# Graph layer: neighbour means, linear attention and a gated two-expert network

A Trainium2 kernel in raw Bass, and a series of changes to it. Each change is traced through the code, then its result is given.

The kernel normalises `x` in quads of 512 rows through two alternating buffers: DVE computes the statistics, ACT writes `xnb`, and PE turns it and accumulates key products. ACT and Pool split the scaled rows into two fp16 parts in `xp`, and SP stores them in `xn_table`. Alongside, the edge lists are loaded, converted and transposed. A later loop over blocks of 256 rows gathers messages from that table, sums them with one-hot matmuls, mixes in the attention result and normalises again, after which the expert layers run. Each engine runs its own program, and named semaphores order the work between engines and DMAs.

## The inputs

The reference program's inputs, by name, type and shape:

~~~text
x: float32 [12500, 256]
src: int32 [212500]
dst: int32 [212500]
edge_weight: float32 [212500]
L0_gnn_W_l: float32 [256, 256]
L0_gnn_b_l: float32 [256]
L0_gnn_W_r: float32 [256, 256]
L0_mix_wq: float32 [256, 256]
L0_mix_bq: float32 [256]
L0_mix_wk: float32 [256, 256]
L0_mix_bk: float32 [256]
L0_mix_wv: float32 [256, 256]
L0_mix_bv: float32 [256]
L0_mix_wo: float32 [256, 256]
L0_mix_bo: float32 [256]
L0_ffn_Wr: float32 [256, 8]
L0_ffn_br: float32 [8]
L0_ffn_W1: float32 [8, 256, 512]
L0_ffn_b1: float32 [8, 512]
L0_ffn_W2: float32 [8, 512, 256]
L0_ffn_b2: float32 [8, 256]
L0_ffn_gamma: float32 [256]
L0_ffn_beta: float32 [256]
~~~

## The kernel

This version passes the check below. Parts that the changes do not touch are left out, as marked.

~~~python
import math
from contextlib import ExitStack
import concourse.bass as bass
from concourse import mybir
F32 = mybir.dt.float32
F16 = mybir.dt.float16
F32R = mybir.dt.float32r
I32 = mybir.dt.int32
ALU = mybir.AluOpType
ACT = mybir.ActivationFunctionType
AX = mybir.AxisListType
P = 128
EPS = 1e-5
def wait(eng, sem, value):
    if not (isinstance(value, int) and value <= 0):
        eng.wait_ge(sem, value)
def build_layer(nc, x, src, dst, W_l, b_l, W_r, wq, bq, wk, bk, wv, bv, wo, bo,
                Wr, br, W1, b1, W2, b2, gamma, beta, out):
    N, D = x.shape
    E = src.shape[0]
    NE, _, F = W1.shape
    C = D // P
    HD = D // 8
    FC = F // P
    NF = 2 * FC
    QT = 4
    QR = QT * P
    NQ = N // QR
    TAIL = N - NQ * QR
    TAILS = [min(P, TAIL - P * s) for s in range(math.ceil(TAIL / P))]
    BN = 2 * P
    NB = math.ceil(N / BN)
    ET = math.ceil(E / P)
    TB = 34
    LAST = ET - (NB - 1) * TB
    NCH = math.ceil(ET / P)
    TCOLS = NB * TB
    BATCH = [(0, 4), (4, 8), (8, 12), (12, 17), (17, 21), (21, 25), (25, 29), (29, 34)]
    NBT = len(BATCH)
    SLOTS = TB // 2
    PARTS = 2
    XS = 2048.0
    RING = 12992
    WIN = P
    LO = [15 * (k // 2) + 7 * (k % 2) - 60 for k in range(TB)]
    CAP = float(math.ceil(N * 1.25 / NE))
    GW = D + 4
    GT = math.ceil(N / P)
    assert TAIL > 0 and len(TAILS) == 2 and NQ % 2 == 0 and NB % 2 == 1 and BN * (NB - 1) == NQ * QR
    xn_table = nc.dram_tensor("xn_table", (N, PARTS * D), F16).ap()
    y_rows = nc.dram_tensor("y_rows", (N, D), F32).ap()
    x1_rows = nc.dram_tensor("x1_rows", (N, D), F32).ap()
    sum_rows = nc.dram_tensor("sum_rows", ((GT + 1) * P, GW), F32).ap()
    with ExitStack() as ctx:
        def sb(name, shape, dtype=F32):
            return ctx.enter_context(nc.sbuf_tensor(name, shape, dtype))
        def sem(name):
            return ctx.enter_context(nc.semaphore(name))
        YT = NB * C * BN - (BN - TAIL)
        yT = sb("yT", [P, YT])
        with nc.sbuf_tensor("mats", [P, 6 * C * D], F32) as mats, nc.sbuf_tensor("edges", [P, 2 * TCOLS], F32) as edges, \
                nc.sbuf_tensor("ring", [P, RING], F32) as ring:
# ... lines 63 to 67 left out
        HS = 4
        PART_WORDS = 2 * C * F + NF * D + 4 * C * QR + 2 * HS * QR
# ... lines 70 to 91 left out
        def mat(n):
            return mats[:, n * C * D:(n + 1) * C * D].rearrange("p (c d) -> p c d", c=C)
# ... lines 94 to 97 left out
        def early(n, whole="yT"):
            at[whole] += n
            return (yT if whole == "yT" else ring)[:, at[whole] - n:at[whole]]
        KXW = D + 1
# ... lines 102 to 148 left out
        def w1(v):
            return v.rearrange("p (e c f) -> p e c f", e=2, c=C)
        def w2(v):
            return v.rearrange("p (f d) -> p f d", d=D)
# ... lines 153 to 165 left out
        b2_b = ohh[:, 0:4 * D].bitcast(F32).rearrange("p (e d) -> p e d", e=2)
        b2a = ohh[:, 4 * D:6 * D].bitcast(F32)
        b2m = ohh[:, 6 * D:8 * D].bitcast(F32)
        y_in = [work[:, u * QT * D:(u + 1) * QT * D].rearrange("p (s d) -> p s d", d=D) for u in range(2)]
        x1_in = [work[:, (2 + u) * QT * D:(3 + u) * QT * D].rearrange("p (s d) -> p s d", d=D) for u in range(2)]
        pa = ctx.enter_context(nc.psum_tensor("pa", [P, 2, 512], F32))
        pc = ctx.enter_context(nc.psum_tensor("pc", [P, 2, 512], F32))
        pd = ctx.enter_context(nc.psum_tensor("pd", [P, 4, 512], F32))
        names = """waits_taken iota_set iota_float mask_step wk_loaded consts_set ident_set raw_padded raw_loaded raw_float raw_turned raw_taken
            flag_a flag_b flag_sum flag_added flag_set w_loaded wlr_turned wlr_taken bias1_set
            x_loaded0 x_loaded1 p1_bn p1_mv p1_rstd p1_stats xs_made hi_made lo_made xn_ready xn_stored0 xn_stored1 xt_turned xt_made
            k_made kb_made ek_made phi_made kx_done kx_taken kxT_made kxT_taken kv_made kv_taken m_made m_taken
            idx_ready gathered0 gathered1 gathered2 gathered3 gathered4 gathered5
            gathered6 gathered7 oh_ready batch_used agg_done agg_taken
            xr_loaded xn2_ready xt2_turned xt2_ready q_made eq_made phq_made nrm_made nrm_eps nrm_rec qhat_made
            cnt_max cnt_rec r0_made r0b_made o_made g1_made x1a_made x1_made d_bn d_mv d_rstd d_stats
            y_made yt_turned yt_ready x1_stored y_stored
            route_step route_exp logits_made ysum_made mean_made picked gates_made gates_spread gates_taken
            w1_loaded0 w1_loaded1 w2_loaded0 w2_loaded1 b2_loaded w1_hi_made w1_split w2_hi_made w2_split yh_made yl_made hh_made hl_made
# ... lines 185 to 190 left out
        def quad_rows(table, q):
            return table[bass.ds(q * QR, QR), :].rearrange("(s p) d -> p s d", p=P)
        def quad_io(eng, table, tile, q, signal, store):
            if isinstance(q, int) and q == NQ:
                pairs = [(tile[0:n, t, :], table[q * QR + t * P:q * QR + t * P + n, :]) for t, n in enumerate(TAILS)]
            else:
                pairs = [(tile[:, :, :], quad_rows(table, q))]
            for a, b in pairs:
                (eng.dma_start(b, a) if store else eng.dma_start(a, b)).then_inc(signal, 16)
        def quad_dmas(q, u):
            if isinstance(q, int) and q == NQ:
                return 16 * (NQ // 2 + len(TAILS))
            return (q - u) * 8 + 16
# ... lines 204 to 211 left out
        def block_dmas(d):
            return 16 * (d + len(TAILS)) if isinstance(d, int) and d == NB - 1 else 16 * (d + 1)
        def over_quads(eng, body, peeled=2, after=None):
            def single(q):
                body(q, q % 2)
                if after:
                    after(q)
            for q in range(peeled):
                single(q)
            with eng.Fori(peeled // 2, NQ // 2 - 1) as i:
                body(2 * i, 0)
                body(2 * i + 1, 1)
            for q in range(NQ - 2, NQ + 1):
                single(q)
        LISTS = 6
# ... lines 227 to 234 left out
        def batch_tiles(b, q):
            k0, k1 = BATCH[q]
            return range(k0, min(k1, LAST) if isinstance(b, int) and b == NB - 1 else k1)
# ... lines 238 to 242 left out
        def is_int(v, n):
            return isinstance(v, int) and v == n
        def whole(q):
            return [(slice(t, t + 1), n) for t, n in enumerate(TAILS)] if is_int(q, NQ) else [(slice(0, QT), P)]
        minus1 = sb("minus1", [P, 1])
        nv, nh, ny = sb("nv", [P, QT]), sb("nh", [P, QT]), sb("ny", [P, QT])
        NEWTON = 3
        RSQRT_STEPS = 3 + 3 * NEWTON
        (R_LG, R_E1, R_RW, R_E2, R_W, R_T, R_W2, R_IO, R_MX1, R_S1, R_MX2, R_S2, R_M, R_I, R_G, R_U) = range(16)
        ROUTE_EXP = (3, 7, 21)
        W_LOADS = 16 * 13
        NG = math.ceil(NCH / 4)
        def hbank(f):
            return (pa if f % 4 < 2 else pc)[:, f % 2, :]
        def y_quad(part, q):
            at = q * 2 * C * BN
            if is_int(q, NQ):
                return [(part[:, c, 0:TAIL], yT[:, at + c * BN:at + c * BN + TAIL]) for c in range(C)]
            return [(part.rearrange("p c (b t) -> p b c t", b=2),
                     yT[:, bass.ds(at, 2 * C * BN)].rearrange("p (b c t) -> p b c t", b=2, c=C))]
        def l2_chunks(q, f):
            return (NF - 1) * q + f + 1 if f >= 0 else (NF - 1) * (q - 1) + NF + f + 1
        def bc(v, n):
            return v.unsqueeze(1).to_broadcast([P, n, v.shape[1]])
        def pair(v):
            return v.rearrange("p (a d) -> p a d", a=2)
        def if_general(eng, program):
            eng.wait_ge(s["flag_set"], 1)
            bad = eng.value_load(flag[0:1, 0:1], min_val=0, max_val=1)
            with eng.If(bad):
                if program:
                    program(eng)
                eng.wait_ge(s["g_done"], 1)
        TILE_A, TILE_B, TILE_C = LO.index(0), 25, 26
        assert LO[TILE_B] == P - 1 and LO[TILE_C] > P - 1 and TILE_C < min(LAST, TB)
        SPLITS = 2 * PARTS - 1
        general_sp = None
        def general_pool(pool):
# ... lines 281 to 284 left out
            with pool.Fori(0, GT + 1) as t:
                pool.dma_start(sum_rows[bass.ds(t * P, P), :], zeros[:, :]).then_inc(s["g_zeroed"], 16)
            pool.wait_ge(s["g_zeroed"], 16 * (GT + 1))
            with pool.Fori(0, ET) as t:
# ... lines 289 to 299 left out
            with pool.Fori(0, GT - 1) as t:
                pool.dma_start(g_back, sum_rows[bass.ds(t * P, P), :]).then_inc(s["g_back_loaded"], 16)
                pool.wait_ge(s["g_split"], SPLITS * (t + 1))
                pool.dma_start(xn_table[bass.ds(t * P, P), :], g_out).then_inc(s["g_mean_stored"], 16)
                pool.wait_ge(s["g_mean_stored"], 16 * t + 16)
            n = N - (GT - 1) * P
# ... lines 306 to 311 left out
        def general_pe(pe):
            with pe.Fori(0, ET) as t:
# ... lines 314 to 316 left out
                pe.wait_ge(s["g_row_made"], t + 1)
                nc.tensor.matmul(pa[:, 1, 0:GW], g_same, g_row, start=True, stop=True).then_inc(s["g_summed"], 1)
        def general_dve(dve):
            V = nc.vector
# ... lines 321 to 326 left out
            with dve.Fori(0, ET) as t:
                V.tensor_tensor(g_dst, rel[:, bass.ds(t, 1)], offs[:, bass.ds(t, 1)], ALU.add)
                V.tensor_copy(g_src, idx[:, bass.ds(t, 1)]).then_inc(s["g_src_set"], 1)
                dve.wait_ge(s["g_src_set"], t + 1)
                V.tensor_copy(g_dsts, g_dst.to_broadcast([P, P])).then_inc(s["g_dsts_made"], 1)
# ... lines 332 to 340 left out
                dve.wait_ge(s["g_tests"], t + 1)
                V.tensor_reduce(g_dup, g_before, AX.X, ALU.max).then_inc(s["g_dup_made"], 1)
                dve.wait_ge(s["g_dup_made"], t + 1)
                V.tensor_tensor(g_dup2, g_dup, g_pad, ALU.max).then_inc(s["g_dup2_made"], 1)
                dve.wait_ge(s["g_dup2_made"], t + 1)
                V.scalar_tensor_tensor(out=g_to, in0=g_gap, scalar=g_dup2, in1=g_dst, op0=ALU.mult, op1=ALU.add)\
# ... lines 347 to 350 left out
            with dve.Fori(0, GT) as t:
                dve.wait_ge(s["g_back_loaded"], 16 * t + 16)
                V.tensor_scalar(g_cnt, g_back[:, D:D + 1], 1.0, None, ALU.max).then_inc(s["g_cnt_made"], 1)
                dve.wait_ge(s["g_cnt_made"], t + 1)
                V.reciprocal(g_cnt, g_cnt).then_inc(s["g_rec_made"], 1)
# ... lines 356 to 390 left out
        def _(sp):
            def edge_list(lst):
                full, rest = (NCH - 1) * P, ET - (NCH - 1) * P
                sp.dma_start(raw[:, 0:NCH - 1, :], lst[0:full * P].rearrange("(c p e) -> p c e", p=P, e=P))\
                    .then_inc(s["raw_loaded"], 16)
                sp.dma_start(raw[0:rest - 1, NCH - 1, :], lst[full * P:(ET - 1) * P].rearrange("(p e) -> p e", e=P))\
                    .then_inc(s["raw_loaded"], 16)
                sp.dma_start(raw[rest - 1:rest, NCH - 1, 0:E - (ET - 1) * P],
                             lst[(ET - 1) * P:E].rearrange("(a e) -> a e", a=1)).then_inc(s["raw_loaded"], 16)
            quad_io(sp, x, xin[0], 0, s["x_loaded0"], False)
            quad_io(sp, x, xin[1], 1, s["x_loaded1"], False)
            sp.wait_ge(s["raw_padded"], 1)
            edge_list(dst)
            def stage1(q, u):
                sp.wait_ge(s["xn_ready"], q + 1)
                if not (isinstance(q, int) and q + 2 > NQ):
                    quad_io(sp, x, xin[u], q + 2, s[f"x_loaded{u}"], False)
                sp.wait_ge(s["lo_made"], q + 1)
                quad_io(sp, xn_table, xp[u], q, s[f"xn_stored{u}"], True)
            def lists(q):
                if q == 1:
                    sp.wait_ge(s["raw_padded"], 2)
                    edge_list(src)
            over_quads(sp, stage1, LISTS, lists)
            if_general(sp, general_sp)
            def stage3(b, u):
                if is_int(b, 0):
                    block_io(sp, x, xr, 0, s["xr_loaded"], False)
                    return
                d = b - 1
                sp.wait_ge(s["r0_made"], d + 1)
                if not is_int(b, NB):
                    block_io(sp, x, xr, b, s["xr_loaded"], False)
                sp.wait_ge(s["x1_made"], d + 1)
                block_io(sp, x1_rows, x1, d, s["x1_stored"], True)
                sp.wait_ge(s["y_made"], d + 1)
                block_io(sp, y_rows, yr, d, s["y_stored"], True)
# ... lines 428 to 458 left out
        @block.gpsimd
        def _(pool):
            pool.iota(iota_i, pattern=[[1, WIN]], base=0, channel_multiplier=0).then_inc(s["iota_set"], 1)
            pool.memset(ident[:, :], 0.0).then_inc(s["ident_set"], 1)
            pool.wait_ge(s["ident_set"], 1)
            pool.affine_select(out=ident[:, :], in_=ident[:, :], compare_op=ALU.not_equal, fill=1.0, base=0,
                               pattern=[[-1, P]], channel_multiplier=1).then_inc(s["ident_set"], 1)
            for t, m in ((wq_s, wq), (wv_s, wv), (wo_s, wo), (wraw[0], W_l), (wraw[1], W_r), (Wr_s, Wr)):
                pool.dma_start(t[:, :, :], m.rearrange("(c p) n -> p c n", p=P)).then_inc(s["w_loaded"], 16)
            for t, v in ((bl_b, b_l), (bo_b, bo), (gamma_b, gamma), (beta_b, beta)):
                pool.dma_start(t[:, :], v.partition_broadcast(P)).then_inc(s["w_loaded"], 16)
            for t, v in ((bv_r, bv), (br_r, br)):
                pool.dma_start(t[:, :], v.rearrange("(a n) -> a n", a=1)).then_inc(s["w_loaded"], 16)
            pool.dma_start(bq_c[:, :], bq.rearrange("(c p) -> p c", p=P), allow_slow_non_contiguous=True)\
                .then_inc(s["w_loaded"], 16)
            pool.iota(offs[:, :], pattern=[[BN, NB], [15, TB // 2], [7, 2]], base=LO[0], channel_multiplier=0)\
                .then_inc(s["iota_set"], 1)
            def stage1(q, u):
                pool.wait_ge(s["xn_ready"], q + 1)
                wait(pool, s["lo_made"], q)
                pool.sem_inc(s["waits_taken"], 1)
                for v, n in whole(q):
                    ins = pool.tensor_scalar(xs[0:n, v, :], xnb[u][0:n, v, 0:D], XS, None, ALU.mult)
                ins.then_inc(s["xs_made"], 1)
                pool.wait_ge(s["xs_made"], q + 1)
                pool.wait_ge(s["hi_made"], q + 1)
                for v, n in whole(q):
                    ins = pool.tensor_tensor(xp[u][0:n, v, D:2 * D], xs[0:n, v, :], xp[u][0:n, v, 0:D], ALU.subtract)
                ins.then_inc(s["lo_made"], 1)
# ... lines 488 to 491 left out
            def stage3(b, u):
                if is_int(b, NB):
                    return
                for q in range(NBT):
                    if not batch_tiles(b, q):
                        continue
                    pool.wait_ge(s["idx_ready"], NBT * b + q + 1)
                    wait(pool, s["batch_used"], NBT * (b - 1) + q + 1)
                    pool.sem_inc(s["waits_taken"], 1)
                    for k in batch_tiles(b, q):
                        pool.indirect_dma_start(
                            out=msgs[:, k, :, :].rearrange("p s d -> p (s d)"), out_offset=None, in_=xn_table[:, :],
                            in_offset=bass.IndirectOffsetOnAxis(ap=idxb[:, k:k + 1], axis=0))\
                            .then_inc(s[f"gathered{q}"], 16)
# ... lines 506 to 532 left out
        def _(act):
            def exp_keys(q, u):
                for pr in range(1 if is_int(q, NQ) else 2):
                    act.wait_ge(s["kb_made"], 2 * q + pr + 1)
                    nc.scalar.activation(ek[pr], kb1[pr], ACT.Exp, bias=minus1[:, :]).then_inc(s["ek_made"], 1)
            def normalise(q, u):
                tiles = list(enumerate(TAILS)) if is_int(q, NQ) else [(t, P) for t in range(QT)]
                act.wait_ge(s["p1_stats"], q + 1)
                if not (isinstance(q, int) and q < 2):
                    act.wait_ge(s["lo_made"], q - 1)
                    act.wait_ge(s["kx_done"], q - 1)
                for t, n in tiles:
                    col = q * QT + t
                    ins = nc.scalar.activation(xnb[u][0:n, t, 0:D], xin[u][0:n, t, :], ACT.Identity,
                                               bias=nmr_a[0:n, bass.ds(col, 1)], scale=rstd_a[0:n, bass.ds(col, 1)])
                ins.then_inc(s["xn_ready"], 1)
                act.wait_ge(s["xn_ready"], q + 1)
                if not (isinstance(q, int) and q < 2):
                    act.wait_ge(s[f"xn_stored{u}"], quad_dmas(q - 2, u))
                for v, n in whole(q):
                    ins = nc.scalar.activation(xp[u][0:n, v, 0:D], xnb[u][0:n, v, 0:D], ACT.Copy, scale=XS)
                ins.then_inc(s["hi_made"], 1)
            def take_turned(q, u):
                act.wait_ge(s["xt_turned"], q + 1)
                w = TAIL if is_int(q, NQ) else QR
                nc.scalar.activation(xTb[u][:, :, 0:w], pd[:, 0:2, 0:w], ACT.Copy).then_inc(s["xt_made"], 1)
            def stage1(q, u):
                exp_keys(q, u)
                if not is_int(q, NQ):
                    take_turned(q + 1, 1 - u)
                if not (isinstance(q, int) and q + 2 > NQ):
                    normalise(q + 2, u)
            def indices(b, q):
                ks = batch_tiles(b, q)
                if not ks:
                    return
                if not is_int(b, 0):
                    act.wait_ge(s[f"gathered{q}"], batch_gathers(b - 1, q))
                nc.scalar.activation(idxb[:, ks[0]:ks[-1] + 1], idx[:, bass.ds(b * TB + ks[0], len(ks))], ACT.Copy)\
                    .then_inc(s["idx_ready"], 1)
            def lists(q):
                if q == NQ - 1:
                    act.wait_ge(s["raw_taken"], 2 * NG)
                    for n in range(NBT):
                        indices(0, n)
            act.dma_start(wk_s[:, :, :], wk.rearrange("(c p) n -> p c n", p=P)).then_inc(s["wk_loaded"], 16)
            act.dma_start(b1k_b[:, :], bk.partition_broadcast(P)).then_inc(s["wk_loaded"], 16)
            act.wait_ge(s["consts_set"], 1)
            nc.scalar.activation(warm, minus1[:, :], ACT.Exp)
            normalise(0, 0)
            take_turned(0, 0)
            normalise(1, 1)
            over_quads(act, stage1, LISTS, lists)
            if_general(act, None)
            def stage3(b, u):
                if is_int(b, 0):
                    for q in range(NBT):
                        indices(1, q)
                    return
                d = b - 1
                tail = is_int(d, NB - 1)
                rows = list(enumerate(TAILS)) if tail else [(0, P), (1, P)]
                more = not (isinstance(b, int) and b + 1 >= NB)
                act.wait_ge(s["xr_loaded"], block_dmas(d))
                wait(act, s["r0_made"], d)
                for t, n in rows:
                    col = d * 2 + t
# ... lines 600 to 609 left out
                act.wait_ge(s["q_made"], d + 1)
                wait(act, s["qhat_made"], d)
                wait(act, s["o_made"], d)
                for c in range(C):
                    nc.scalar.activation(pq[:, c * BN:(c + 1) * BN], pd[:, 1, c * BN:(c + 1) * BN], ACT.Exp,
# ... lines 615 to 622 left out
                act.wait_ge(s["d_stats"], d + 1)
                wait(act, s["y_stored"], 16 * d)
                wait(act, s["yt_turned"], d)
                for t, n in rows:
                    ins = nc.scalar.activation(yr[0:n, t * D:(t + 1) * D], x1[0:n, t * D:(t + 1) * D], ACT.Identity,
# ... lines 628 to 654 left out
            def hidden(q, f):
                w = TAIL if is_int(q, NQ) else QR
                act.wait_ge(s["h_made"], NF * q + f + 1)
                wait(act, s["hl_made"], NF * q + f - 1)
                nc.scalar.activation(h_full[f % 2][:, 0:w], hbank(f)[:, 0:w], ACT.Gelu,
                                     bias=b1_c[:, f // FC, f % FC:f % FC + 1]).then_inc(s["h_act"], 1)
                act.wait_ge(s["h_act"], NF * q + f + 1)
                if f == HS - 1:
                    wait(act, s["o5_made"], 2 * q)
                else:
                    wait(act, s["l2_done"], l2_chunks(q, f - HS))
                nc.scalar.activation(h_hi[f % HS][:, 0:w], h_full[f % 2][:, 0:w], ACT.Copy).then_inc(s["hh_made"], 1)
            act.wait_ge(s["logits_made"], 1)
# ... lines 668 to 688 left out
        def _(pe):
            mm = nc.tensor.matmul
            def add_keys(q, u):
                tiles = list(enumerate(TAILS)) if is_int(q, NQ) else [(t, P) for t in range(QT)]
                for t, n in tiles:
                    if t % 2 == 0:
                        pe.wait_ge(s["phi_made"], 2 * q + t // 2 + 1)
                    for c in range(C):
                        ins = mm(pc[:, c, 0:KXW], phi[0:n, t, c * P:(c + 1) * P], xnb[u][0:n, t, :],
                                 start=is_int(q, 0) and t == 0, stop=is_int(q, NQ) and t == len(TAILS) - 1)
                ins.then_inc(s["kx_done"], 1)
            def stage1(q, u):
                tiles = list(enumerate(TAILS)) if is_int(q, NQ) else [(t, P) for t in range(QT)]
                pe.wait_ge(s["xn_ready"], q + 1)
                for t, n in tiles:
                    for c in range(C):
                        ins = nc.tensor.transpose(pd[:, c, t * P:t * P + n], xnb[u][0:n, t, c * P:(c + 1) * P],
                                                  ident[0:n, 0:n])
                ins.then_inc(s["xt_turned"], 1)
                if not is_int(q, 0):
                    add_keys(q - 1, 1 - u)
                else:
                    pe.wait_ge(s["wk_loaded"], 32)
                pe.wait_ge(s["xt_made"], q + 1)
                for pr in range(len(tiles) // 2):
                    for t, n in tiles[2 * pr:2 * pr + 2]:
                        for c in range(C):
                            ins = mm(pd[0:n, 2 + pr, (t % 2) * D:(t % 2 + 1) * D], xTb[u][:, c, t * P:t * P + n],
                                     wk_s[:, c, :], start=c == 0, stop=c == C - 1)
                    ins.then_inc(s["k_made"], 1)
            def turn_list(n, groups):
                pe.wait_ge(s["raw_float"], n + 1)
                for g in groups:
                    wait(pe, s["raw_taken"], NG * n + g - 1)
                    for c in range(4 * g, min(4 * g + 4, NCH)):
                        ins = nc.tensor.transpose(pa[:, g % 2, (c % 4) * P:(c % 4 + 1) * P], rawf[:, c, :],
                                                  ident[:, :])
                    ins.then_inc(s["raw_turned"], 1)
            def lists(q):
                if 1 <= q <= 4:
                    turn_list((q - 1) // 2, range(NG // 2) if q % 2 else range(NG // 2, NG))
                if q == 5:
                    pe.wait_ge(s["raw_taken"], 2 * NG)
                    pe.wait_ge(s["w_loaded"], W_LOADS)
                    for n in range(2):
                        for o in range(C):
                            for c in range(C):
                                ins = nc.tensor.transpose(pa[:, n, c * D + o * P:c * D + (o + 1) * P],
                                                          wraw[n][:, o, c * P:(c + 1) * P], ident[:, :])
                    ins.then_inc(s["wlr_turned"], 1)
                if q == NQ - 1:
                    pe.wait_ge(s["flag_sum"], 1)
                    pe.wait_ge(s["wlr_taken"], 1)
                    mm(pa[0:1, 0, 0:1], cntp[:, 0:1], ones[:, 0:1], start=True, stop=True).then_inc(s["flag_added"], 1)
            pe.wait_ge(s["ident_set"], 2)
            pe.wait_ge(s["consts_set"], 1)
# ... lines 745 to 766 left out
            def turn_xn(d):
                pe.wait_ge(s["xn2_ready"], d + 1)
                wait(pe, s["nrm_eps"], d)
                for h in range(2):
                    n = TAILS[h] if is_int(d, NB - 1) else P
# ... lines 772 to 775 left out
            def queries(d):
                pe.wait_ge(s["xt2_ready"], d + 1)
                wait(pe, s["yt_ready"], d)
                for o in range(C):
                    for c in range(C):
# ... lines 781 to 789 left out
            def products(d):
                pe.wait_ge(s["agg_taken"], d + 1)
                pe.wait_ge(s["qhat_made"], d + 1)
                wait(pe, s["x1_made"], d)
                for h in range(2):
                    t = [(aggS, wlT), (xT2, wrT)]
# ... lines 796 to 811 left out
            HOOKS = {1: turn_xn, 5: queries, 10: normalizers, 18: products, 28: turn_y}
            def stage3(b, u):
                if is_int(b, NB):
                    for k in sorted(HOOKS):
                        HOOKS[k](b - 1)
                    return
                last_block = is_int(b, NB - 1)
                for q in range(NBT):
                    ks = batch_tiles(b, q)
                    for k in ks:
                        if k in HOOKS and not is_int(b, 0):
                            HOOKS[k](b - 1)
                        if k == ks[0]:
                            pe.wait_ge(s["oh_ready"], NBT * b + q + 1)
                            pe.wait_ge(s[f"gathered{q}"], batch_gathers(b, q))
                        slot = k % SLOTS
                        parts = []
                        for db in (-1, 0, 1):
                            c0, c1 = max(LO[k], db * BN), min(LO[k] + WIN, (db + 1) * BN)
                            if c0 < c1 and not (db < 0 and is_int(b, 0)) and not (db > 0 and last_block):
                                parts.append((db, c0 - db * BN, c1 - db * BN, c0 - LO[k]))
                        for db, c0, c1, o0 in parts:
                            v = (u + db) % 2
                            first = (db == 1 and LO[k - 1] + WIN <= BN) or (is_int(b, 0) and k == 0)
                            if db == 1 and first:
                                wait(pe, s["agg_taken"], b)
                            closing = (db == -1 and LO[k + 1] >= 0) or (last_block and k == LAST - 1)
                            o1 = o0 + c1 - c0
                            for c in range(C):
                                for part in range(PARTS):
                                    mm(pa[:, v, c * BN + c0:c * BN + c1], msgs[:, k, part, c * P:(c + 1) * P],
                                       oh[:, slot, o0:o1], start=first and c == 0 and part == 0, stop=closing,
                                       skip_group_check=True)
                            ins = mm(pc[:, v, c0:c1], ones_h[:, :], oh[:, slot, o0:o1], start=first, stop=closing,
                                     skip_group_check=True)
                            if closing:
                                ins.then_inc(s["agg_done"], 1)
                    if ks and not (last_block and ks[-1] == LAST - 1):
                        ins.then_inc(s["batch_used"], 1)
# ... lines 851 to 855 left out
            pe.wait_ge(s["gates_made"], 1)
            mm(pd[:, 1, 0:2], ones[0:1, :], gates[0:1, :], start=True, stop=True).then_inc(s["gates_spread"], 1)
            def layer1(q, u, f):
                w = TAIL if is_int(q, NQ) else QR
# ... lines 860 to 862 left out
                if is_int(q, 0):
                    pe.wait_ge(s["w1_split"], e + 1)
                wait(pe, s["h_act"], NF * q + f - 3)
                for c in range(C):
                    for wp, yp in ((W1_hi, y_hi), (W1_hi, y_lo), (W1_lo, y_hi)):
# ... lines 868 to 870 left out
            def layer2(q, u, f):
# ... lines 872 to 874 left out
                if f == 0:
                    wait(pe, s["z_made"], 2 * q - 2)
                tiles = list(enumerate(TAILS)) if is_int(q, NQ) else [(t, P) for t in range(QT)]
                hh, hl = h_hi[f % HS], h_lo[f % HS]
# ... lines 879 to 887 left out
            LAG = 2
# ... lines 889 to 900 left out
        def _(dve):
            V = nc.vector
# ... lines 903 to 908 left out
            V.memset(idx[:, NCH * P:TCOLS], 0)
            for u in range(2):
                V.memset(xnb[u][:, :, D:KXW], 1.0)
            V.memset(ones[:, :], 1.0).then_inc(s["mask_step"], 1)
            dve.wait_ge(s["mask_step"], 1)
            for h in range(P // HD):
                ins = V.memset(mask[h * HD:(h + 1) * HD, h * HD:(h + 1) * HD], 1.0)
            ins.then_inc(s["consts_set"], 1)
            V.memset(raw[:, NCH - 1, :], -(1 << 20)).then_inc(s["raw_padded"], 1)
            def row_stats(tiles, bn, m, r, done, value, rs, nm):
                wait(dve, s[done], value - 1)
                for t, (v, n) in enumerate(tiles):
                    ins = V.bn_stats(bst[0:n, t, :], v)
                ins.then_inc(s[bn], 1)
                dve.wait_ge(s[bn], value)
                dve.sem_inc(s["waits_taken"], 1)
                for t, (v, n) in enumerate(tiles):
                    ins = V.bn_aggr(mv[0:n, t, :], bst[0:n, t, :])
                ins.then_inc(s[m], 1)
                dve.wait_ge(s[m], value)
                k = len(tiles)
                v, h, ys, yi = nv[:, 0:k], nh[:, 0:k], rs, ny[:, 0:k]
                chain = [RSQRT_STEPS * (value - 1)]
                def then(ins):
                    chain[0] = chain[0] + 1
                    ins.then_inc(s[r], 1)
                    dve.wait_ge(s[r], chain[0])
                then(V.tensor_scalar(v, mv[:, 0:k, 1], EPS, None, ALU.add))
                then(V.tensor_scalar(h.bitcast(I32), v.bitcast(I32), 1, None, ALU.logical_shift_right))
                then(V.tensor_scalar(yi.bitcast(I32), h.bitcast(I32), -1.0, float(0x5F3759DF), ALU.mult, ALU.add))
                for n in range(NEWTON):
                    then(V.tensor_tensor(h, yi, yi, ALU.mult))
                    then(V.scalar_tensor_tensor(out=h, in0=h, scalar=-0.5, in1=v, op0=ALU.mult, op1=ALU.mult))
                    then(V.scalar_tensor_tensor(out=ys if n == NEWTON - 1 else yi, in0=h, scalar=1.5, in1=yi,
                                                op0=ALU.add, op1=ALU.mult))
                V.scalar_tensor_tensor(out=nm, in0=mv[:, 0:k, 0], scalar=-1.0, in1=rs, op0=ALU.mult, op1=ALU.mult)\
                    .then_inc(s[done], 1)
            def keys(q):
                np_ = 1 if is_int(q, NQ) else 2
                wait(dve, s["phi_made"], 2 * q)
                for pr in range(np_):
                    dve.wait_ge(s["k_made"], 2 * q + pr + 1)
                    V.tensor_tensor(pair(kb1[pr]), pair(pd[:, 2 + pr, :]), bc(b1k_b[:, :], 2), ALU.add)\
                        .then_inc(s["kb_made"], 1)
                for pr in range(np_):
                    dve.wait_ge(s["ek_made"], 2 * q + pr + 1)
                    V.scalar_tensor_tensor(out=phi[:, 2 * pr:2 * pr + 2, :], in0=pair(ek[pr]), scalar=1.0,
                                           in1=pair(kb1[pr]), op0=ALU.min, op1=ALU.max).then_inc(s["phi_made"], 1)
            def quad_stats(q, u):
                tiles = list(enumerate(TAILS)) if is_int(q, NQ) else [(t, P) for t in range(QT)]
                dve.wait_ge(s[f"x_loaded{u}"], quad_dmas(q, u))
                row_stats([(xin[u][0:n, t, :], n) for t, n in tiles], "p1_bn", "p1_mv", "p1_rstd", "p1_stats", q + 1,
                          rstd_a[:, bass.ds(q * QT, len(tiles))], nmr_a[:, bass.ds(q * QT, len(tiles))])
            def stage1(q, u):
                if not (isinstance(q, int) and q + 2 > NQ):
                    quad_stats(q + 2, u)
                if is_int(q, 0):
                    dve.wait_ge(s["bias1_set"], 1)
                keys(q)
            def float_list(n):
                dve.wait_ge(s["raw_loaded"], 48 * (n + 1))
                V.tensor_copy(rawf, raw).then_inc(s["raw_float"], 1)
                if n == 0:
                    dve.wait_ge(s["raw_float"], 1)
                    V.memset(raw[:, NCH - 1, :], 0).then_inc(s["raw_padded"], 1)
            def take_list(n, groups):
                if n == 0:
                    dve.wait_ge(s["iota_set"], 2)
# ... lines 977 to 985 left out
            def lists(q):
                if q == 0:
                    float_list(0)
                if 1 <= q <= 4:
                    take_list((q - 1) // 2, range(NG // 2) if q % 2 else range(NG // 2, NG))
                if q == 2:
                    float_list(1)
                if q == 5:
                    dve.wait_ge(s["wlr_turned"], 1)
                    V.tensor_copy(wlT[:, :, :], pair(pa[:, 0, :]))
                    V.tensor_copy(wrT[:, :, :], pair(pa[:, 1, :])).then_inc(s["wlr_taken"], 1)
                    V.tensor_scalar(bq1_c[:, :], bq_c[:, :], 1.0, None, ALU.add)
                    dve.wait_ge(s["raw_taken"], 2 * NG)
                    dve.wait_ge(s["raw_float"], 2)
                    V.tensor_scalar(inside[0], rel, 0.0, None, ALU.is_ge).then_inc(s["flag_a"], 1)
                if q == NQ - 2:
                    dve.wait_ge(s["flag_a"], 1)
                    V.scalar_tensor_tensor(out=inside[1], in0=rel, scalar=WIN - 1.0, in1=inside[0], op0=ALU.is_le,
                                           op1=ALU.mult).then_inc(s["flag_b"], 1)
                    dve.wait_ge(s["flag_b"], 1)
                    V.tensor_reduce(cntp[:, :], inside[1], AX.X, ALU.add).then_inc(s["flag_sum"], 1)
                if q == NQ - 1:
                    dve.wait_ge(s["flag_added"], 1)
                    V.tensor_scalar(flag[:, :], pa[0:1, 0, 0:1], float(E), None, ALU.is_lt).then_inc(s["flag_set"], 1)
            quad_stats(0, 0)
            quad_stats(1, 1)
            dve.wait_ge(s["iota_set"], 1)
            V.tensor_copy(iota_f[:, :], iota_i).then_inc(s["iota_float"], 1)
            dve.wait_ge(s["wk_loaded"], 32)
            V.tensor_scalar(b1k_b[:, :], b1k_b[:, :], 1.0, None, ALU.add).then_inc(s["bias1_set"], 1)
            over_quads(dve, stage1, LISTS, lists)
            dve.wait_ge(s["kx_done"], NQ + 1)
# ... lines 1018 to 1024 left out
            dve.wait_ge(s["kv_made"], 1)
            V.tensor_tensor(kvT, pair(pd[:, 2, 0:C * P]), bc(mask, 2), ALU.mult).then_inc(s["kv_taken"], 1)
            dve.wait_ge(s["m_made"], 1)
            V.tensor_copy(M_s[:, :, :], pair(pd[:, 3, :])).then_inc(s["m_taken"], 1)
            if_general(dve, general_dve)
            dve.wait_ge(s["iota_float"], 1)
            dve.wait_ge(s["raw_taken"], 2 * NG)
            dve.wait_ge(s["p1_stats"], NQ + 1)
            def one_hots(b, q):
                ks = batch_tiles(b, q)
                if not ks:
                    return
                wait(dve, s["batch_used"], NBT * b + q - NBT // 2 + 1)
                m, slot = len(ks), ks[0] % SLOTS
                where = rel[:, bass.ds(b * TB + ks[0], m)].unsqueeze(2).to_broadcast([P, m, WIN])
                V.tensor_tensor(oh[:, slot:slot + m, :], bc(iota_f[:, :], m), where, ALU.is_equal)\
                    .then_inc(s["oh_ready"], 1)
            def stage3(b, u):
                if is_int(b, 0):
                    for q in range(NBT):
                        one_hots(b, q)
                    return
                edges_left = not is_int(b, NB)
                d = b - 1
                if edges_left:
                    for q in range(NBT // 2):
                        one_hots(b, q)
                dve.wait_ge(s["eq_made"], d + 1)
                V.scalar_tensor_tensor(out=pq, in0=pq, scalar=1.0, in1=qb, op0=ALU.min, op1=ALU.max)\
                    .then_inc(s["phq_made"], 1)
                dve.wait_ge(s["xn2_ready"], d + 1)
                wait(dve, s["x1a_made"], d)
                V.tensor_tensor(r0, xr, xn2, ALU.add).then_inc(s["r0_made"], 1)
                dve.wait_ge(s["r0_made"], d + 1)
                V.tensor_tensor(pair(r0), pair(r0), bc(bo_b[:, :], 2), ALU.add).then_inc(s["r0b_made"], 1)
                dve.wait_ge(s["agg_done"], d + 1)
                wait(dve, s["o_made"], d)
                wait(dve, s["x1_made"], d)
                wait(dve, s["agg_taken"], d)
                V.tensor_scalar(rc[:, :], pc[:, 1 - u, 0:BN], 1.0, XS, ALU.max, ALU.mult).then_inc(s["cnt_max"], 1)
                dve.wait_ge(s["cnt_max"], d + 1)
                V.reciprocal(rc[:, :], rc[:, :]).then_inc(s["cnt_rec"], 1)
                dve.wait_ge(s["cnt_rec"], d + 1)
                V.tensor_tensor(pair(aggS), pair(pa[:, 1 - u, :]), bc(rc[:, :], 2), ALU.mult)\
                    .then_inc(s["agg_taken"], 1)
                dve.wait_ge(s["nrm_made"], d + 1)
                V.tensor_scalar(qb, pd[:, 0, :], 1e-6, None, ALU.add).then_inc(s["nrm_eps"], 1)
                dve.wait_ge(s["nrm_eps"], d + 1)
                V.reciprocal(qb, qb).then_inc(s["nrm_rec"], 1)
                dve.wait_ge(s["nrm_rec"], d + 1)
                V.tensor_tensor(pq, pq, qb, ALU.mult).then_inc(s["qhat_made"], 1)
                if edges_left:
                    for q in range(NBT // 2, NBT):
                        one_hots(b, q)
                dve.wait_ge(s["o_made"], d + 1)
                V.tensor_tensor(pair(aggS), pd[:, 2:4, 0:D], bc(bl_b[:, :], 2), ALU.add).then_inc(s["g1_made"], 1)
                dve.wait_ge(s["g1_made"], d + 1)
                dve.wait_ge(s["r0b_made"], d + 1)
                V.scalar_tensor_tensor(out=aggS, in0=aggS, scalar=0.0, in1=r0, op0=ALU.max, op1=ALU.add)\
                    .then_inc(s["x1a_made"], 1)
                dve.wait_ge(s["x1a_made"], d + 1)
                wait(dve, s["x1_stored"], 16 * d)
                wait(dve, s["y_made"], d)
                V.tensor_tensor(pair(x1), pair(aggS), pd[:, 2:4, D:2 * D], ALU.add).then_inc(s["x1_made"], 1)
                dve.wait_ge(s["x1_made"], d + 1)
                rows = TAILS if is_int(d, NB - 1) else [P, P]
                row_stats([(x1[0:n, t * D:(t + 1) * D], n) for t, n in enumerate(rows)],
                          "d_bn", "d_mv", "d_rstd", "d_stats", d + 1, rstd2[:, 0:2], nmr2[:, 0:2])
# ... lines 1093 to 1103 left out
            def row(n, w=NE, at=0):
                return rt[:, n, at:at + w]
# ... lines 1106 to 1171 left out
            def tiles_of(q):
                return list(enumerate(TAILS)) if is_int(q, NQ) else [(t, P) for t in range(QT)]
# ... lines 1174 to 1201 left out
_INS = ["x", "src", "dst", "L0_gnn_W_l", "L0_gnn_b_l", "L0_gnn_W_r", "L0_mix_wq", "L0_mix_bq", "L0_mix_wk", "L0_mix_bk",
        "L0_mix_wv", "L0_mix_bv", "L0_mix_wo", "L0_mix_bo", "L0_ffn_Wr", "L0_ffn_br", "L0_ffn_W1", "L0_ffn_b1",
        "L0_ffn_W2", "L0_ffn_b2", "L0_ffn_gamma", "L0_ffn_beta"]
def kernel(**inputs):
# ... lines 1206 to 1210 left out
    for name in _INS:
        a = np.ascontiguousarray(inputs[name])
        arrays[f"in_{name}"] = a
        args.append(nc.dram_tensor(f"in_{name}", a.shape, mybir.dt.from_np(a.dtype), kind="ExternalInput").ap())
    out = nc.dram_tensor("out", inputs["x"].shape, F32, kind="ExternalOutput").ap()
# ... lines 1216 to 1219 left out
~~~

## The check

Each version is built for the chip and then run in the instruction-level simulator with its race detector on. The run must end, and the outputs must be finite and agree with the reference within bounds. A version can fail by a data race (a PSUM bank conflict among them), a semaphore race, a deadlock, NaN or inf, wrong values, a read of memory that it has not written, or a refusal by the build. The simulator fills memory that was never written with NaN and refuses most reads of bytes that still belong to an earlier tile.

## Change 1, to the kernel above

~~~diff
--- before.py
+++ after.py
@@ -250,7 +250,7 @@
         RSQRT_STEPS = 3 + 3 * NEWTON
         (R_LG, R_E1, R_RW, R_E2, R_W, R_T, R_W2, R_IO, R_MX1, R_S1, R_MX2, R_S2, R_M, R_I, R_G, R_U) = range(16)
         ROUTE_EXP = (3, 7, 21)
-        W_LOADS = 16 * 13
+        W_LOADS, B_LOADS = 16 * 6, 16 * 7
         NG = math.ceil(NCH / 4)
         def hbank(f):
             return (pa if f % 4 < 2 else pc)[:, f % 2, :]
~~~

The change lowers `W_LOADS` from thirteen loads' worth of increments to six and defines a `B_LOADS` constant for the other seven. Two things are to be checked: whether PE's wait on `w_loaded` still proves that both `wraw` matrices have landed before they are transposed, and whether every reader of `bq_c`, `bl_b` and the other bias tiles is ordered after its load.

Pool issues thirteen `dma_start` calls on `w_loaded`, six matrices and then seven bias vectors, with no wait between them. Each adds 16, so the counter ends at 208. `wraw[0]` and `wraw[1]` are the fourth and fifth loads, and PE transposes them after `pe.wait_ge(s["w_loaded"], W_LOADS)`, now 96. The Trainium skill's page "DMA: Bandwidth & Descriptors" says that a DMA's engines finish independently and that loads in flight on one semaphore fill each other's count. The 96 can therefore come from the six matrices, or partly from bias loads issued later while rows of `wraw` are still on the way. Different sets of increments can meet the wait, which is a semaphore race.

`bq_c` is the thirteenth load. DVE reads it into `bq1_c` after `wlr_turned`, which PE raises behind the same wait, so 96 of 208 leaves that read unordered too. `B_LOADS` enters no wait. This second fault lies behind the first, since DVE cannot reach its read until PE has passed the ambiguous wait.

Verdict: it fails with a semaphore race.

Result: the version failed with a semaphore race.

~~~text
SemaphoreRace: PE (I-3001) waits for semaphore $117 w_loaded >= 96, which can be met by Pool (I-378) (incremented it to 16), Pool (I-379) (incremented it to 32), Pool (I-380) (incremented it to 48), Pool (I-381) (incremented it to 64), Pool (I-382) (incremented it to 80), Pool (I-383) (incremented it to 96) and also by Pool (I-385) (incremented it to 128), Pool (I-386) (incremented it to 144), Pool (I-387) (incremented it to 160), Pool (I-388) (incremented it to 176), Pool (I-389) (incremented it to 192), Pool (I-390) (incremented it to 208): on hardware the wait may pass after either.
~~~

## Change 2, to the kernel above

~~~diff
--- before.py
+++ after.py
@@ -172,7 +172,7 @@
         pc = ctx.enter_context(nc.psum_tensor("pc", [P, 2, 512], F32))
         pd = ctx.enter_context(nc.psum_tensor("pd", [P, 4, 512], F32))
         names = """waits_taken iota_set iota_float mask_step wk_loaded consts_set ident_set raw_padded raw_loaded raw_float raw_turned raw_taken
-            flag_a flag_b flag_sum flag_added flag_set w_loaded wlr_turned wlr_taken bias1_set
+            flag_a flag_b flag_sum flag_added flag_set w_loaded biases_loaded wlr_turned wlr_taken bias1_set
             x_loaded0 x_loaded1 p1_bn p1_mv p1_rstd p1_stats xs_made hi_made lo_made xn_ready xn_stored0 xn_stored1 xt_turned xt_made
             k_made kb_made ek_made phi_made kx_done kx_taken kxT_made kxT_taken kv_made kv_taken m_made m_taken
             idx_ready gathered0 gathered1 gathered2 gathered3 gathered4 gathered5
@@ -250,7 +250,7 @@
         RSQRT_STEPS = 3 + 3 * NEWTON
         (R_LG, R_E1, R_RW, R_E2, R_W, R_T, R_W2, R_IO, R_MX1, R_S1, R_MX2, R_S2, R_M, R_I, R_G, R_U) = range(16)
         ROUTE_EXP = (3, 7, 21)
-        W_LOADS = 16 * 13
+        W_LOADS, B_LOADS = 16 * 6, 16 * 7
         NG = math.ceil(NCH / 4)
         def hbank(f):
             return (pa if f % 4 < 2 else pc)[:, f % 2, :]
@@ -401,10 +401,19 @@
             quad_io(sp, x, xin[1], 1, s["x_loaded1"], False)
             sp.wait_ge(s["raw_padded"], 1)
             edge_list(dst)
+            for t, v in ((bl_b, b_l), (bo_b, bo), (gamma_b, gamma), (beta_b, beta)):
+                sp.dma_start(t[:, :], v.partition_broadcast(P)).then_inc(s["biases_loaded"], 16)
+            for t, v in ((bv_r, bv), (br_r, br)):
+                sp.dma_start(t[:, :], v.rearrange("(a n) -> a n", a=1)).then_inc(s["biases_loaded"], 16)
+            sp.dma_start(bq_c[:, :], bq.rearrange("(c p) -> p c", p=P), allow_slow_non_contiguous=True)\
+                .then_inc(s["biases_loaded"], 16)
             def stage1(q, u):
                 sp.wait_ge(s["xn_ready"], q + 1)
                 if not (isinstance(q, int) and q + 2 > NQ):
                     quad_io(sp, x, xin[u], q + 2, s[f"x_loaded{u}"], False)
+                if not is_int(q, 0):
+                    store_parts(q - 1, 1 - u)
+            def store_parts(q, u):
                 sp.wait_ge(s["lo_made"], q + 1)
                 quad_io(sp, xn_table, xp[u], q, s[f"xn_stored{u}"], True)
             def lists(q):
@@ -412,6 +421,7 @@
                     sp.wait_ge(s["raw_padded"], 2)
                     edge_list(src)
             over_quads(sp, stage1, LISTS, lists)
+            store_parts(NQ, 0)
             if_general(sp, general_sp)
             def stage3(b, u):
                 if is_int(b, 0):
@@ -465,12 +475,6 @@
                                pattern=[[-1, P]], channel_multiplier=1).then_inc(s["ident_set"], 1)
             for t, m in ((wq_s, wq), (wv_s, wv), (wo_s, wo), (wraw[0], W_l), (wraw[1], W_r), (Wr_s, Wr)):
                 pool.dma_start(t[:, :, :], m.rearrange("(c p) n -> p c n", p=P)).then_inc(s["w_loaded"], 16)
-            for t, v in ((bl_b, b_l), (bo_b, bo), (gamma_b, gamma), (beta_b, beta)):
-                pool.dma_start(t[:, :], v.partition_broadcast(P)).then_inc(s["w_loaded"], 16)
-            for t, v in ((bv_r, bv), (br_r, br)):
-                pool.dma_start(t[:, :], v.rearrange("(a n) -> a n", a=1)).then_inc(s["w_loaded"], 16)
-            pool.dma_start(bq_c[:, :], bq.rearrange("(c p) -> p c", p=P), allow_slow_non_contiguous=True)\
-                .then_inc(s["w_loaded"], 16)
             pool.iota(offs[:, :], pattern=[[BN, NB], [15, TB // 2], [7, 2]], base=LO[0], channel_multiplier=0)\
                 .then_inc(s["iota_set"], 1)
             def stage1(q, u):
@@ -546,6 +550,7 @@
                     ins = nc.scalar.activation(xnb[u][0:n, t, 0:D], xin[u][0:n, t, :], ACT.Identity,
                                                bias=nmr_a[0:n, bass.ds(col, 1)], scale=rstd_a[0:n, bass.ds(col, 1)])
                 ins.then_inc(s["xn_ready"], 1)
+            def first_part(q, u):
                 act.wait_ge(s["xn_ready"], q + 1)
                 if not (isinstance(q, int) and q < 2):
                     act.wait_ge(s[f"xn_stored{u}"], quad_dmas(q - 2, u))
@@ -560,8 +565,12 @@
                 exp_keys(q, u)
                 if not is_int(q, NQ):
                     take_turned(q + 1, 1 - u)
+                if not (is_int(q, 0) or is_int(q, NQ - 1) or is_int(q, NQ)):
+                    first_part(q + 1, 1 - u)
                 if not (isinstance(q, int) and q + 2 > NQ):
                     normalise(q + 2, u)
+                if is_int(q, NQ - 2):
+                    first_part(NQ, u)
             def indices(b, q):
                 ks = batch_tiles(b, q)
                 if not ks:
@@ -580,8 +589,10 @@
             act.wait_ge(s["consts_set"], 1)
             nc.scalar.activation(warm, minus1[:, :], ACT.Exp)
             normalise(0, 0)
+            first_part(0, 0)
             take_turned(0, 0)
             normalise(1, 1)
+            first_part(1, 1)
             over_quads(act, stage1, LISTS, lists)
             if_general(act, None)
             def stage3(b, u):
@@ -730,6 +741,7 @@
                 if q == 5:
                     pe.wait_ge(s["raw_taken"], 2 * NG)
                     pe.wait_ge(s["w_loaded"], W_LOADS)
+                    pe.wait_ge(s["biases_loaded"], B_LOADS)
                     for n in range(2):
                         for o in range(C):
                             for c in range(C):
@@ -915,7 +927,7 @@
                 ins = V.memset(mask[h * HD:(h + 1) * HD, h * HD:(h + 1) * HD], 1.0)
             ins.then_inc(s["consts_set"], 1)
             V.memset(raw[:, NCH - 1, :], -(1 << 20)).then_inc(s["raw_padded"], 1)
-            def row_stats(tiles, bn, m, r, done, value, rs, nm):
+            def row_stats(tiles, bn, m, r, done, value, rs, nm, fill=()):
                 wait(dve, s[done], value - 1)
                 for t, (v, n) in enumerate(tiles):
                     ins = V.bn_stats(bst[0:n, t, :], v)
@@ -928,10 +940,14 @@
                 dve.wait_ge(s[m], value)
                 k = len(tiles)
                 v, h, ys, yi = nv[:, 0:k], nh[:, 0:k], rs, ny[:, 0:k]
-                chain = [RSQRT_STEPS * (value - 1)]
+                chain, steps = [RSQRT_STEPS * (value - 1)], [0]
                 def then(ins):
                     chain[0] = chain[0] + 1
+                    steps[0] += 1
                     ins.then_inc(s[r], 1)
+                    for at_step, work in fill:
+                        if at_step == steps[0]:
+                            work()
                     dve.wait_ge(s[r], chain[0])
                 then(V.tensor_scalar(v, mv[:, 0:k, 1], EPS, None, ALU.add))
                 then(V.tensor_scalar(h.bitcast(I32), v.bitcast(I32), 1, None, ALU.logical_shift_right))
~~~

The change moves the bias loads from Pool to SP under `biases_loaded`, delays the `xp` scaling and `xn_table` stores, and gives `row_stats` an optional `fill`. Two things are to be checked: whether `first_part`, `normalise` and `store_parts` wait on each other without a cycle while protecting `xp` and `xnb`, and whether PE's `biases_loaded` wait orders every bias reader after the loads.

In ACT's `stage1(q)`, `first_part(q + 1, 1 - u)` waits for the store of quad q − 1. SP issues it in its own `stage1(q)` after `xn_ready` at q + 1 and `lo_made` at q; Pool gives the latter after `first_part(q - 1)`, two ACT stages back. `normalise(q + 2, u)` waits for `lo_made` and `kx_done` at q + 1. The first follows `first_part(q)` one stage back; the second follows `exp_keys(q, u)`, which opens the same stage. Every awaited event hangs on earlier ACT work, so no circle forms. `xp[u]` is rewritten only after its store is counted, and `xnb[u]` only after Pool and PE have read it. Quads 0 and 1 are scaled in the prologue, quad NQ at stage NQ − 2, and `store_parts(NQ, 0)` stores the last.

Seven SP loads give 7 × 16 = 112, `B_LOADS`; six Pool loads give 96, `W_LOADS`. Both are full totals. PE waits for both before `wlr_turned`, and DVE waits for that before reading `bq_c`, then `bl_b` and `bo_b` in `stage3`.

Verdict: it passes the check.

Result: the version passed the check.

## Change 3, on top of change 2

~~~diff
--- before.py
+++ after.py
@@ -959,28 +959,37 @@
                                                 op0=ALU.add, op1=ALU.mult))
                 V.scalar_tensor_tensor(out=nm, in0=mv[:, 0:k, 0], scalar=-1.0, in1=rs, op0=ALU.mult, op1=ALU.mult)\
                     .then_inc(s[done], 1)
-            def keys(q):
-                np_ = 1 if is_int(q, NQ) else 2
-                wait(dve, s["phi_made"], 2 * q)
-                for pr in range(np_):
-                    dve.wait_ge(s["k_made"], 2 * q + pr + 1)
-                    V.tensor_tensor(pair(kb1[pr]), pair(pd[:, 2 + pr, :]), bc(b1k_b[:, :], 2), ALU.add)\
-                        .then_inc(s["kb_made"], 1)
-                for pr in range(np_):
-                    dve.wait_ge(s["ek_made"], 2 * q + pr + 1)
-                    V.scalar_tensor_tensor(out=phi[:, 2 * pr:2 * pr + 2, :], in0=pair(ek[pr]), scalar=1.0,
-                                           in1=pair(kb1[pr]), op0=ALU.min, op1=ALU.max).then_inc(s["phi_made"], 1)
-            def quad_stats(q, u):
+            def add_bias(q, pr):
+                if pr == 0:
+                    wait(dve, s["phi_made"], 2 * q)
+                dve.wait_ge(s["k_made"], 2 * q + pr + 1)
+                V.tensor_tensor(pair(kb1[pr]), pair(pd[:, 2 + pr, :]), bc(b1k_b[:, :], 2), ALU.add)\
+                    .then_inc(s["kb_made"], 1)
+            def feature(q, pr):
+                dve.wait_ge(s["ek_made"], 2 * q + pr + 1)
+                V.scalar_tensor_tensor(out=phi[:, 2 * pr:2 * pr + 2, :], in0=pair(ek[pr]), scalar=1.0,
+                                       in1=pair(kb1[pr]), op0=ALU.min, op1=ALU.max).then_inc(s["phi_made"], 1)
+            def quad_stats(q, u, fill=()):
                 tiles = list(enumerate(TAILS)) if is_int(q, NQ) else [(t, P) for t in range(QT)]
                 dve.wait_ge(s[f"x_loaded{u}"], quad_dmas(q, u))
                 row_stats([(xin[u][0:n, t, :], n) for t, n in tiles], "p1_bn", "p1_mv", "p1_rstd", "p1_stats", q + 1,
-                          rstd_a[:, bass.ds(q * QT, len(tiles))], nmr_a[:, bass.ds(q * QT, len(tiles))])
+                          rstd_a[:, bass.ds(q * QT, len(tiles))], nmr_a[:, bass.ds(q * QT, len(tiles))], fill)
             def stage1(q, u):
-                if not (isinstance(q, int) and q + 2 > NQ):
-                    quad_stats(q + 2, u)
+                def second_pair():
+                    add_bias(q, 1)
+                    feature(q, 0)
                 if is_int(q, 0):
                     dve.wait_ge(s["bias1_set"], 1)
-                keys(q)
+                if not (isinstance(q, int) and q + 2 > NQ):
+                    quad_stats(q + 2, u, [(RSQRT_STEPS - 3, lambda: add_bias(q, 0)), (RSQRT_STEPS, second_pair)])
+                    feature(q, 1)
+                elif q < NQ:
+                    add_bias(q, 0)
+                    second_pair()
+                    feature(q, 1)
+                else:
+                    add_bias(q, 0)
+                    feature(q, 0)
             def float_list(n):
                 dve.wait_ge(s["raw_loaded"], 48 * (n + 1))
                 V.tensor_copy(rawf, raw).then_inc(s["raw_float"], 1)
~~~

The change splits `keys` into `add_bias` and `feature` and issues most of that work inside the `row_stats` chain through `fill`. Two things are to be checked: whether the waits on `k_made` and `ek_made` inside the chain can always be met before `p1_stats` is raised, and whether `kb1` and `phi` are rewritten only after their earlier readers have finished.

DVE's `stage1(q)` runs the chain of quad q + 2, where `then` is called 3 + 3 × 3 = 12 times. `add_bias(q, 0)` sits at step 9, `second_pair` at step 12. `k_made` for quad q needs `add_keys(q - 1)`, whose features DVE finished in the stage before, and `take_turned(q)`, which stands in ACT's `stage1(q - 1)`. `ek_made` needs `exp_keys(q)`, which opens ACT's `stage1(q)`; `normalise(q + 2)`, the waiter for `p1_stats` at q + 3, comes after it. Nothing that the chain awaits stands behind the `p1_stats` it has yet to raise.

`add_bias(q, 0)` waits for `phi_made` at 2q, so every feature of quad q − 1 is done, and each followed its `ek_made`: both readers of `kb1` are finished, for `add_bias(q, 1)` as well. `phi` is read by `add_keys(q - 1)`, issued before the key matmuls of quad q. The Trainium skill's page "TensorE: Matmul & The Clock Gate" says matmuls complete in program order, so `k_made` at 2q + 1 ends those reads before `feature` writes. The tail keeps one pair.

Verdict: it passes the check.

Result: the version passed the check.
